# A change to a kernel

A Trainium2 kernel in Tile for eight cores. Each change is traced through the code before it is run; then its result is given, and at the end why.

## The inputs

From the reference program:

~~~python
kernel_name = 'mk_sandwich_d1_jaxref_r4_fad10a'
~~~

The reference program's inputs, by name, type and shape, before any split over the cores:

~~~text
L0_attn_x: bfloat16 [4, 1024, 256]
L0_attn_Wc_down: bfloat16 [256, 128]
L0_attn_Wq_up: bfloat16 [128, 256]
L0_attn_Wkv_up: bfloat16 [128, 32]
L0_attn_Wc_proj: bfloat16 [256, 256]
L0_ffn_centroids: bfloat16 [8, 256]
L0_ffn_ln_g: bfloat16 [8, 256]
L0_ffn_ln_b: bfloat16 [8, 256]
L0_ffn_W1: bfloat16 [8, 256, 1024]
L0_ffn_b1: bfloat16 [8, 1024]
L0_ffn_W2: bfloat16 [8, 1024, 256]
L0_ffn_b2: bfloat16 [8, 256]
~~~

## The kernel

This version passes the check below. Parts that the changes do not touch are left out, as marked.

~~~python
import contextlib
import ml_dtypes
import numpy as np
from concourse import mybir
import concourse.bass as bass
from concourse.libnrt import ArmIdentity
from concourse.kernels.custom_comms.operand import get_peer_info
dt = mybir.dt
AF = mybir.ActivationFunctionType
ALU = mybir.AluOpType
ET = mybir.EngineType
AX = mybir.AxisListType
F32, F16, BF = dt.float32, dt.float16, dt.bfloat16
EPS = 1e-5
GROUPS = [[0, 1], [2, 3]]
CAP = 64
NOV = 3
RANGE2 = 256.0
HIGH = 100000
AHEAD = 2
def input_shard_spec():
    return {"L0_attn_x": (("core_a", "core_b"), None, None)}
def _tables():
    p = np.arange(128)
    ident = np.eye(128)
    upper = (p[:, None] < p[None, :]).astype(np.float64)
    ones = np.ones((128, 128))
    iota = np.tile(np.arange(896)[None], (128, 1))
    blocks = np.zeros((128, 512))
    for e in range(8):
        blocks[e, 64 * e:64 * e + 64] = 1
    cols = np.stack([p + 128 * s for s in range(5)] + [0 * p, 640 + (p % 64), 0 * p, 0 * p, 0 * p], 1)
    const_d = np.tile((512 - 64 - 64 * np.arange(8))[None], (128, 1))
    t16 = np.concatenate([ident, upper, ones, iota, blocks, cols, const_d, p[:, None]], 1).astype(np.float16)
    offs = {}
    o = 0
    for n, w in (("ident", 128), ("upper", 128), ("ones", 128), ("iota", 896), ("blocks", 512), ("cols", 10), ("const_d", 8), ("pcol", 1)):
        offs[n] = (o, w)
        o += w
    tok = np.array([2 * (i % 64) + i // 64 for i in range(128)])
    mask = np.stack([(tok[:, None] <= 2 * np.arange(64)[None] + a) for a in range(2)]).astype(np.float16) * np.float16(65504)
    col = np.arange(-768, 1024)
    tok2 = 128 * (col // 128) + tok[col % 128]
    mask2 = np.stack([np.where(tok2[None] <= 2 * p[:, None] + a, 0.0, -1e30) for a in range(2)]).astype(ml_dtypes.bfloat16)
    return t16, offs, mask, mask2
def kernel(tc, ins, outs):
    nc = tc.nc
    out = outs[0]
    x = ins["L0_attn_x"]
    t16, offs, mask_np, mask2_np = _tables()
    d_t16 = nc.inline_tensor(t16, name="k_t16")
    d_mask = nc.inline_tensor(mask_np, name="k_mask")
    d_mask2 = nc.inline_tensor(mask2_np, name="k_mask2")
    with contextlib.ExitStack() as es:
        cst = es.enter_context(tc.tile_pool(name="cst", bufs=1))
        wk = es.enter_context(tc.tile_pool(name="wk", bufs=2))
        pp = es.enter_context(tc.tile_pool(name="pp", bufs=13))
        ps_s = es.enter_context(tc.tile_pool(name="ps_s", bufs=2, space=bass.MemoryType.PSUM))
        ps_v = es.enter_context(tc.tile_pool(name="ps_v", bufs=1, space=bass.MemoryType.PSUM))
        ps_w = es.enter_context(tc.tile_pool(name="ps_w", bufs=2, space=bass.MemoryType.PSUM))
        pro_es = contextlib.ExitStack()
        pro = pro_es.enter_context(tc.tile_pool(name="pro", bufs=1))
        def psum_v(dtype=F32):
            return ps_v.tile([128, 1024 if dtype == F32 else 2048], dtype, name="v", tag="v")
        PVs = [None, None]
        def psum_s():
            return ps_s.tile([128, 2, 512], F32, name="s", tag="s")
        def psum_w(dtype=F32):
            return ps_w.tile([128, 512 if dtype == F32 else 1024], dtype, name="w", tag="w")
        xt = pro.tile([128, 4, 2, 256], BF, name="xt")
        def load_x(j, eng):
            eng.dma_start(out=xt[:, j], in_=x[0, 256 * j:256 * j + 256, :].rearrange("(p s) d -> p s d", s=2))
        T16 = cst.tile([128, t16.shape[1]], F16, name="T16")
        wc = cst.tile([128, 2, 128], BF, name="wc")
        wq = cst.tile([128, 256], BF, name="wq")
        wkv = cst.tile([128, 32], BF, name="wkv")
# ... lines 77 to 87 left out
        mask = cst.tile([128, 64], F16, name="mask")
        xo = cst.tile([128, 4, 256], BF, name="xo")
        mask2 = pro.tile([128, 1792], BF, name="mask2")
        wp = cst.tile([128, 2, 256], BF, name="wp")
        cen = cst.tile([8, 256], BF, name="cen")
        lng = cst.tile([128, 256], BF, name="lng")
        lnb = cst.tile([128, 256], BF, name="lnb")
        b2 = cst.tile([128, 256], BF, name="b2")
        b1 = cst.tile([128, 1024], BF, name="b1")
        W1 = cst.tile([128, 8, 2, 1024], BF, name="W1")
        W2 = cst.tile([128, 8, 8, 256], BF, name="W2")
        mhalf = cst.tile([128, 8], F32, name="mhalf")
        nc.gpsimd.memset(mhalf[:], -0.5)
        wqp = cst.tile([128, 16, 32], BF, name="wqp")
        wkp = cst.tile([128, 4, 32], BF, name="wkp")
        v_sb = cst.tile([128, 8, 32], F16, name="v_sb")
        def zero(t):
            nc.gpsimd.memset(t.bitcast(dt.uint32), 0)
        zero(wkp[:].rearrange("p r c -> p (r c)"))
# ... lines 107 to 118 left out
        for dst, key in ((lng, "ln_g"), (lnb, "ln_b"), (b2, "b2"), (b1, "b1")):
# ... lines 120 to 122 left out
        for e in range(0, 8, 2):
            nc.sync.dma_start(out=W2[:, e:e + 2], in_=ins["L0_ffn_W2"][e:e + 2].rearrange("e (k p) d -> p e k d", p=128))
        def tab(n, rows=128):
            o, w = offs[n]
            return T16[0:rows, o:o + w]
        ident, upper, ones = tab("ident"), tab("upper"), tab("ones")
        xn = pro.tile([128, 4, 2, 256], F16, name="xn")
        xnT = pro.tile([128, 2, 4, 256], F16, name="xnT")
        latT = pro.tile([128, 4, 256], F16, name="latT")
        kT = cst.tile([128, 1024], F16, name="kT")
        qT = cst.tile([128, 4, 512], F16, name="qT")
        sqk = pro.tile([32, 1024], BF, name="sqk")
        sqq = pro.tile([128, 4, 512], BF, name="sqq")
        mv1 = cst.tile([128, 4, 2, 2], F32, name="mv1")
        rs1 = cst.tile([128, 4, 2], F32, name="rs1")
        latv = latT[:].rearrange("l j t -> l (j t)").rearrange("l (b c) -> l b c", c=128)
        def rsqrt(dst, src, on_act):
            if on_act:
                nc.scalar.activation(dst, src, AF.Ln)
                nc.scalar.activation(dst, dst, AF.Exp, scale=-0.5)
            else:
                n = src.shape[-1]
                nc.gpsimd.tensor_tensor(out=dst, in0=src, in1=mhalf[:, 0:n], op=ALU.pow)
        def copy(dst, src, on_act):
            if on_act:
                nc.scalar.copy(out=dst, in_=src)
            else:
                nc.vector.tensor_copy(out=dst, in_=src)
        def pro_stats(j, on_act):
            st = wk.tile([128, 2, 6], F32, name="st")
            for s in range(2):
                nc.vector.bn_stats(out=st[:, s], in_=xt[:, j, s])
            for s in range(2):
                nc.vector.bn_aggr(out=mv1[:, j, s], in_=st[:, s])
            nc.vector.tensor_scalar(rs1[:, j], mv1[:, j, :, 1], EPS, None, op0=ALU.add)
            rsqrt(rs1[:, j], rs1[:, j], on_act)
        def pro_norm(j):
            for s in range(2):
                nc.vector.tensor_scalar(xn[:, j, s], xt[:, j, s], mv1[:, j, s, 0:1], rs1[:, j, s:s + 1], op0=ALU.subtract, op1=ALU.mult)
        def pro_xT(j, act):
            pT = psum_w(F16)
            for k in range(2):
                for s in range(2):
                    nc.tensor.transpose(pT[:, (2 * k + s) * 128:(2 * k + s) * 128 + 128], xn[:, j, s, 128 * k:128 * k + 128], ident)
            for k in range(2):
                src = pT[:, 256 * k:256 * k + 256].rearrange("p (s h c) -> p h s c", s=2, h=2)
                dst = xnT[:, k, j].rearrange("p (h s c) -> p h s c", h=2, s=2)
                copy(dst, src, act and k == 0)
        def pro_lat(j, act):
            pl = psum_w()
            for k in range(2):
                nc.tensor.matmul(pl[:, 0:256], wc[:, k], xnT[:, k, j], start=(k == 0), stop=(k == 1))
            copy(latT[:, j], pl[:, 0:256], act)
        def pro_kv(j, act):
            pk = psum_w()
            nc.tensor.matmul(pk[:, 0:256], wkp[:].rearrange("p r c -> p (r c)"), latT[:, j], start=True, stop=True)
            for h in range(2):
                nc.tensor.matmul(pk[:, 256 + 16 * h:272 + 16 * h], latT[:, j, 128 * h:128 * h + 128], wkv[:, 16:32], start=True, stop=True)
            nc.vector.tensor_scalar(kT[:, 256 * j:256 * j + 256], pk[:, 0:256], kbias[:], None, op0=ALU.add)
            copy(v_sb[:, 2 * j:2 * j + 2, 1:17], pk[:, 256:288].rearrange("p (h c) -> p h c", h=2), act)
        def pro_q(jj, hg, act):
            pq = psum_w()
            for i in range(2):
                g = 2 * hg + i
                nc.tensor.matmul(pq[:, 256 * i:256 * i + 256], wqp[:, 4 * g:4 * g + 4].rearrange("p h c -> p (h c)"),
                                 latv[:, 4 * jj:4 * jj + 4, bass.ds(par * 64, 64)], start=True, stop=True)
            copy(qT[:, 2 * hg:2 * hg + 2, 256 * jj:256 * jj + 256], pq[:, 0:512].rearrange("p (g c) -> p g c", g=2), act)
        def squares_k():
            nc.vector.tensor_tensor(out=sqk[:], in0=kT[0:32], in1=kT[0:32], op=ALU.mult)
        def squares_q(jj):
            nc.vector.tensor_tensor(out=sqq[:, :, 256 * jj:256 * jj + 256], in0=qT[:, :, 256 * jj:256 * jj + 256], in1=qT[:, :, 256 * jj:256 * jj + 256], op=ALU.mult)
        def chunks(grp):
            q0, w = 128 * grp[0], 128 * len(grp)
            for kb in range(2 * grp[-1] + 2):
                c0 = max(q0, 64 * kb)
                n = q0 + w - c0
                gpc = 2 if n > 128 else 4
                for g0 in range(0, 4, gpc):
                    for rp in range(2):
                        yield kb, c0, n, gpc, g0, rp
        def score_exp(P, ch):
            kb, c0, n, gpc, g0, rp = ch
            sc = psum_s()
            for gi in range(gpc):
                for ri in range(2):
                    r = 2 * rp + ri
                    nc.tensor.matmul(sc[:, ri, gi * n:(gi + 1) * n], kT[32 * r:32 * r + 32, 128 * kb:128 * kb + 128],
                                     qT[32 * r:32 * r + 32, g0 + gi, c0:c0 + n], start=True, stop=True)
            nc.scalar.activation(P[:, :, 0:gpc * n], sc[:, :, 0:gpc * n], AF.Exp, scale=0.25)
        def newP():
            return pp.tile([128, 2, 512], F16, name="P", tag="P")
        def diag_mask(P, ch):
            kb, c0, n, gpc, g0, rp = ch
            if c0 == 64 * kb:
                pview = P[:, :, 0:gpc * n].rearrange("p r (g c) -> p r g c", g=gpc)
                nc.vector.tensor_tensor(out=pview[:, :, :, 0:64], in0=pview[:, :, :, 0:64],
                                        in1=mask[:].unsqueeze(1).unsqueeze(1).to_broadcast([128, 2, gpc, 64]), op=ALU.min)
        def add_values(pair, grp):
# ... lines 221 to 225 left out
            PV = PVs[gi_]
# ... lines 227 to 233 left out
        cT = cst.tile([128, 2, 8], BF, name="cT")
        gT = cst.tile([128, 2, 8], F32, name="gT")
        bT = cst.tile([128, 2, 8], F32, name="bT")
        def small_tables():
            pc = psum_w(BF)
            for k in range(2):
                for i, src in enumerate((cen, lng, lnb)):
                    nc.tensor.transpose(pc[:, 16 * i + 8 * k:16 * i + 8 * k + 8], src[0:8, 128 * k:128 * k + 128], identb[:])
            for i, dst in enumerate((cT, gT, bT)):
                nc.vector.tensor_copy(out=dst[:], in_=pc[:, 16 * i:16 * i + 16].rearrange("p (k e) -> p k e", k=2))
        def pairs(grp):
            chs = list(chunks(grp))
            return [(chs[i], chs[i + 1]) for i in range(0, len(chs), 2)]
# ... lines 247 to 250 left out
        kbias = cst.tile([128, 1], F32, name="kbias")
        nc.vector.tensor_reduce(out=kbias[:], in_=ident.rearrange("p (r c) -> p r c", r=4)[:, :, 16:17].rearrange("p r c -> p (r c)"), axis=AX.X, op=ALU.add)
        sel32 = cst.tile([128, 1], F32, name="sel32")
        nc.vector.tensor_reduce(out=sel32[:], in_=ident.rearrange("p (r c) -> p r c", r=4)[:, :, 0:16], axis=AX.XY, op=ALU.add)
        sel = cst.tile([128, 1], BF, name="sel")
        nc.vector.tensor_copy(out=sel[:], in_=sel32[:])
        ident32 = cst.tile([128, 128], F32, name="ident32")
        nc.gpsimd.tensor_copy(out=ident32[:], in_=ident)
        identb = cst.tile([8, 8], BF, name="identb")
# ... lines 260 to 279 left out
        A, B = GROUPS
        pairsA, pairsB = pairs(A), pairs(B)
        def scored(pair):
            res = []
            for ch in pair:
                P = newP()
                score_exp(P, ch)
                diag_mask(P, ch)
                res.append((P, ch))
            return tuple(res)
        def attend(todo, grp):
            prev = None
            for pair in todo:
                cur = scored(pair)
                if prev:
                    add_values(prev, grp)
                prev = cur
            return prev
        with tc.manual_schedule(engines={ET.PE}), tc.high_priority(offset=HIGH):
# ... lines 299 to 302 left out
        with tc.manual_schedule(engines={ET.PE}), tc.high_priority(offset=HIGH):
# ... lines 304 to 312 left out
        nm = wk.tile([128, 2], F32, name="nm")
# ... lines 314 to 318 left out
        nmr = wk.tile([1, 2], F32, name="nmr")
        nc.vector.tensor_reduce(out=nmr[:], in_=pnt[0:1, 0:256].rearrange("p (a b) -> p a b", a=2), axis=AX.X, op=ALU.max)
        safe = cst.tile([1, 1], dt.int32, name="safe")
        nc.vector.tensor_scalar(safe[:], nmr[:, 0:1], nmr[:, 1:2], RANGE2, op0=ALU.mult, op1=ALU.is_le)
        ok = nc.values_load(safe[0:1, 0:1], engines=[ET.PE, ET.Activation, ET.DVE, ET.Pool, ET.SP], min_val=0, max_val=1)
        with tc.If(ok == 0):
            nc.sync.dma_start(out=mask2[:], in_=d_mask2[bass.ds(par, 1)].rearrange("o p c -> (o p) c"))
            with tc.For_i(0, 4) as j:
                mrow = wk.tile([128, 4, 128], F16, name="mrow", bufs=1)
                nc.vector.memset(mrow[:], 0.0)
                mq = wk.tile([128, 4, 128], F16, name="mq", bufs=1)
                nc.vector.tensor_copy(out=mq[:], in_=qT[:, :, bass.ds(j * 128, 128)])
                mm = wk.tile([128, 1024], BF, name="mm", bufs=1)
# ... lines 332 to 341 left out
                for g in range(4):
                    nc.tensor.transpose(pm[:, 128 * g:128 * g + 128], mrow[:, g], ident)
                nc.vector.tensor_tensor(out=mq[:], in0=pm[:, 0:512].rearrange("p (g c) -> p g c", g=4), in1=mq[:], op=ALU.add)
                nc.vector.tensor_copy(out=qT[:, :, bass.ds(j * 128, 128)], in_=mq[:])
            add_values(attend(pairsA, A), A)
            for pair in ahead:
# ... lines 348 to 351 left out
        late = es.enter_context(tc.tile_pool(name="late", bufs=1))
# ... lines 353 to 356 left out
        W1x = late.tile([128, NOV, 2, 1024], BF, name="W1x")
        W2x = late.tile([128, NOV, 8, 256], BF, name="W2x")
        c32 = cst.tile([128, 10], F32, name="c32")
        tail = [False]
        flip = [0]
        wn = [0]
        spare = []
        def evac(dst, src, relu=False):
            flip[0] ^= 1
            if tail[0] and flip[0]:
                if relu:
                    nc.scalar.activation(dst, src, AF.Relu)
                else:
                    nc.scalar.copy(out=dst, in_=src)
            elif relu:
                nc.vector.tensor_scalar(dst, src, 0.0, None, op0=ALU.max)
            else:
                nc.vector.tensor_copy(out=dst, in_=src)
        def work():
            wn[0] += 1
            if tail[0] and wn[0] % 3:
                if not spare:
                    sc = psum_s()
                    spare.extend([sc[:, 0], sc[:, 1]])
                return spare.pop(0)
            return psum_w()
        nsl = 512 + CAP * NOV
        ne = CAP * NOV
        V = [{}, {}]
        def front(gi_, grp):
            nt = len(grp)
            PV = PVs[gi_]
            small = psum_v if tail[0] else psum_w
            G = f"g{gi_}"
            t_sb = cst.tile([128, nt, 256], F32, name="t_" + G)
            xln = cst.tile([128, nt, 256], F16, name="xln_" + G)
            xn4 = cst.tile([128, nt, 256], F16, name="xn4_" + G)
            OH = cst.tile([128, nt, 8], F16, name="OH_" + G)
            cc = cst.tile([128, nt], F32, name="cc_" + G)
            idx = cst.tile([128, nt], F32, name="idx_" + G)
            yu = wk.tile([128, 4, 256], F16, name="yu", bufs=1)
            for hb in range(2):
                if tail[0] and hb == 0:
                    nc.scalar.mul(out=yu[:, 0:2], in_=PV[:, 0:2], mul=1.0 / 256)
                else:
                    nc.vector.tensor_scalar(yu[:, 2 * hb:2 * hb + 2], PV[:, 2 * hb:2 * hb + 2], 1.0 / 256, None, op0=ALU.mult)
            yield
            pu = small(F16)
            for t in range(nt):
# ... lines 406 to 408 left out
            rden = wk.tile([128, nt, 16], F32, name="rden", bufs=1)
            nc.vector.reciprocal(rden[:], puv[:, :, :, 0])
            y = wk.tile([128, nt, 16, 16], F16, name="y", bufs=1)
# ... lines 412 to 419 left out
            yT = wk.tile([128, 2 * nt, 128], F16, name="yT", bufs=1)
# ... lines 421 to 423 left out
            st2 = wk.tile([128, nt, 6], F32, name="st2")
            mv2 = wk.tile([128, nt, 2], F32, name="mv2")
            rs2 = wk.tile([128, nt], F32, name="rs2")
# ... lines 427 to 436 left out
            st3 = wk.tile([128, nt, 6], F32, name="st3")
            mv3 = wk.tile([128, nt, 2], F32, name="mv3")
            ve3 = wk.tile([128, 2, nt], F32, name="ve3")
            rs3 = wk.tile([128, 2, nt], F32, name="rs3")
# ... lines 441 to 460 left out
            xT = wk.tile([128, 4, 128], F16, name="xT", bufs=1)
# ... lines 462 to 467 left out
            lg = wk.tile([128, nt, 8], F32, name="lg")
            nc.vector.tensor_copy(out=lg[:], in_=plg[:, 0:8 * nt].rearrange("p (t e) -> p t e", e=8))
            ix = wk.tile([128, nt, 8], dt.uint32, name="ix")
            mx = wk.tile([128, nt, 8], F32, name="mx")
# ... lines 472 to 477 left out
                nc.vector.tensor_scalar(OH[:, t], tab("iota")[:, 0:8], idx[:, t:t + 1], None, op0=ALU.is_equal)
# ... lines 479 to 487 left out
            slot = cst.tile([128, nt], F32, name="slot_" + G)
            rk = wk.tile([128, 2, nt], F32, name="rk")
            tmp = wk.tile([128, nt, 8], F32, name="tmp")
            nc.vector.tensor_tensor(out=tmp[:], in0=OH[:], in1=prk[:, 0:8 * nt].rearrange("p (t e) -> p t e", e=8), op=ALU.mult)
            nc.vector.tensor_reduce(out=rk[:, 0], in_=tmp[:], axis=AX.X, op=ALU.add)
            cnt = wk.tile([128, 8], F32, name="cnt")
            nc.vector.tensor_copy(out=cnt[:], in_=prk[:, 8 * nt:8 * nt + 8])
            novf = wk.tile([128, 8], F32, name="novf")
            nc.vector.tensor_scalar(novf[:], cnt[:], float(CAP), None, op0=ALU.is_gt)
            for k in range(2, NOV + 1):
                nc.vector.scalar_tensor_tensor(novf[:], cnt[:], float(CAP * k), novf[:], op0=ALU.is_gt, op1=ALU.add)
            incl = wk.tile([128, 8], F32, name="incl")
            nc.vector.tensor_tensor_scan(incl[:], ones[:, 0:8], novf[:], 0.0, op0=ALU.mult, op1=ALU.add)
            exi = cst.tile([1, 8], dt.int32, name="exi_" + G)
            exc = wk.tile([128, NOV, 8], F32, name="exc")
            exf = cst.tile([128, NOV], F32, name="exf_" + G)
            nc.vector.tensor_tensor(out=exc[:], in0=incl[:].unsqueeze(1).to_broadcast([128, NOV, 8]),
                                    in1=tab("iota")[:, 0:NOV].unsqueeze(2).to_broadcast([128, NOV, 8]), op=ALU.is_le)
            nc.vector.tensor_reduce(out=exf[:], in_=exc[:], axis=AX.X, op=ALU.add)
            nc.vector.tensor_scalar(exf[:], exf[:], 7.0, None, op0=ALU.min)
            nc.vector.tensor_copy(out=exi[:, 0:NOV], in_=exf[0:1])
            for k in range(NOV):
                ex = nc.sync.value_load(exi[0:1, k:k + 1], min_val=0, max_val=7)
                nc.sync.dma_start(out=W1x[:, k], in_=ins["L0_ffn_W1"][bass.ds(ex, 1)].rearrange("o (k p) f -> p (o k) f", p=128))
                nc.sync.dma_start(out=W2x[:, k], in_=ins["L0_ffn_W2"][bass.ds(ex, 1)].rearrange("o (k p) d -> p (o k) d", p=128))
            V[gi_].update(locals())
            dd = wk.tile([128, 8], F32, name="dd")
            nc.vector.tensor_tensor(out=dd[:], in0=incl[:], in1=novf[:], op=ALU.subtract)
            nc.vector.scalar_tensor_tensor(dd[:], dd[:], float(CAP), tab("const_d"), op0=ALU.mult, op1=ALU.add)
            tmp2 = wk.tile([128, nt, 8], F32, name="tmp2")
            nc.vector.tensor_tensor(out=tmp2[:], in0=OH[:], in1=dd[:].unsqueeze(1).to_broadcast([128, nt, 8]), op=ALU.mult)
            nc.vector.tensor_reduce(out=rk[:, 1], in_=tmp2[:], axis=AX.X, op=ALU.add)
            nc.vector.scalar_tensor_tensor(slot[:], rk[:, 0], float(CAP), rk[:, 1], op0=ALU.is_ge, op1=ALU.mult)
            nc.vector.tensor_tensor(out=slot[:], in0=slot[:], in1=rk[:, 0], op=ALU.add)
            nc.vector.scalar_tensor_tensor(slot[:], idx[:], float(CAP), slot[:], op0=ALU.mult, op1=ALU.add)
            V[gi_].update(locals())
            yield
        def dispatch(gi_, grp):
            nt = len(grp)
            v = V[gi_]
            slot, exf, xn4 = v["slot"], v["exf"], v["xn4"]
            Pm = late.tile([128, nt, nsl], F16, name="Pm")
            for t in range(nt):
                nc.vector.tensor_scalar(Pm[:, t], tab("iota")[:, 0:nsl], slot[:, t:t + 1], None, op0=ALU.is_equal)
            oho = late.tile([128, NOV, CAP], F16, name="oho")
            nc.vector.tensor_tensor(out=oho[:], in0=exf[:].unsqueeze(2).to_broadcast([128, NOV, CAP]),
                                    in1=tab("pcol").unsqueeze(1).to_broadcast([128, NOV, CAP]), op=ALU.is_equal)
            ohf = oho[:].rearrange("p k c -> p (k c)")
            yield
            yield
            xs = late.tile([128, 2, nsl], F16, name="xs")
            for k in range(2):
                pd = work()
                for t in range(nt):
                    nc.tensor.matmul(pd[:, 0:512], xn4[:, t, 128 * k:128 * k + 128], Pm[:, t, 0:512], start=(t == 0), stop=(t == nt - 1))
                nc.vector.tensor_tensor(out=xs[:, k, 0:512].rearrange("p (e c) -> p e c", e=8), in0=pd[:, 0:512].rearrange("p (e c) -> p e c", e=8),
                                        in1=gT[:, k].unsqueeze(2).to_broadcast([128, 8, 64]), op=ALU.mult)
                nc.vector.tensor_tensor(out=xs[:, k, 0:512], in0=xs[:, k, 0:512], in1=bx[:, k], op=ALU.add)
                yield
            ne = CAP * NOV
            pg = work()
            for k in range(2):
                nc.tensor.matmul(pg[:, ne * k:ne * k + ne], lng[:, 128 * k:128 * k + 128], ohf, start=True, stop=True)
            gx = wk.tile([128, 2 * ne], F32, name="gx", bufs=1)
            evac(gx[:], pg[:, 0:2 * ne])
            pd = work()
            for k in range(2):
                for t in range(nt):
                    nc.tensor.matmul(pd[:, ne * k:ne * k + ne], xn4[:, t, 128 * k:128 * k + 128], Pm[:, t, 512:nsl], start=(t == 0), stop=(t == nt - 1))
            xe = wk.tile([128, 2 * ne], F32, name="xe", bufs=1)
            nc.vector.tensor_tensor(out=xe[:], in0=pd[:, 0:2 * ne], in1=gx[:], op=ALU.mult)
            pb = work()
            for k in range(2):
                nc.tensor.matmul(pb[:, ne * k:ne * k + ne], lnb[:, 128 * k:128 * k + 128], ohf, start=True, stop=True)
            nc.vector.tensor_tensor(out=xs[:, :, 512:nsl], in0=pb[:, 0:2 * ne].rearrange("p (k c) -> p k c", k=2), in1=xe[:].rearrange("p (k c) -> p k c", k=2), op=ALU.add)
            yield
            V[gi_].update(locals())
        def begin(gi_):
            V[gi_]["hT"] = late.tile([128, 8, nsl], F16, name="hT")
            V[gi_]["ysb"] = late.tile([128, 6, 256], F16, name="ysb", bufs=2)
        def fixed(gi_, grp):
            v = V[gi_]
            xs, hT, ysb = v["xs"], v["hT"], v["ysb"]
            for f in range(8):
                ph = work()
                nc.tensor.matmul(ph[:, 0:512], b1[:, 128 * f:128 * f + 128], tab("blocks"), start=True, stop=False, skip_group_check=True)
                for e in range(8):
                    for k in range(2):
                        nc.tensor.matmul(ph[:, 64 * e:64 * e + 64], W1[:, e, k, 128 * f:128 * f + 128], xs[:, k, 64 * e:64 * e + 64],
                                         start=False, stop=(k == 1), skip_group_check=True)
                    if e == 3:
                        yield
                evac(hT[:, f, 0:512], ph[:, 0:512], relu=True)
                yield
            for ep in range(4):
                py2 = work()
                nc.tensor.matmul(py2[:, 0:256], tab("blocks")[:, 128 * ep:128 * ep + 128], b2[:], start=True, stop=False, skip_group_check=True)
                for f in range(8):
                    for i in range(2):
                        e = 2 * ep + i
                        nc.tensor.matmul(py2[64 * i:64 * i + 64, 0:256], hT[:, f, 64 * e:64 * e + 64], W2[:, e, f], start=False, stop=(f == 7), skip_group_check=True)
                    if f == 3:
                        yield
                evac(ysb[:, ep], py2[:, 0:256])
                yield
        def extra(gi_, grp):
            v = V[gi_]
            xs, hT, ysb, ohf = v["xs"], v["hT"], v["ysb"], v["ohf"]
            for f0 in range(0, 8, 2):
                ph = work()
                for f in range(f0, f0 + 2):
                    o = ne * (f - f0)
                    nc.tensor.matmul(ph[:, o:o + ne], b1[:, 128 * f:128 * f + 128], ohf, start=(f == f0), stop=False, skip_group_check=True)
                    for b in range(NOV):
                        for k in range(2):
                            nc.tensor.matmul(ph[:, o + 64 * b:o + 64 * b + 64], W1x[:, b, k, 128 * f:128 * f + 128], xs[:, k, 512 + 64 * b:576 + 64 * b],
                                             start=False, stop=(k == 1), skip_group_check=True)
                evac(hT[:, f0:f0 + 2, 512:nsl], ph[:, 0:2 * ne].rearrange("p (f c) -> p f c", f=2), relu=True)
                yield
            for b0 in range(0, NOV, 2):
                nb = min(2, NOV - b0)
                py2 = work()
                nc.tensor.matmul(py2[0:64 * nb, 0:256], ohf[:, 64 * b0:64 * (b0 + nb)], b2[:], start=True, stop=False, skip_group_check=True)
                for f in range(8):
                    for i in range(nb):
                        o = 512 + 64 * (b0 + i)
                        nc.tensor.matmul(py2[64 * i:64 * i + 64, 0:256], hT[:, f, o:o + 64], W2x[:, b0 + i, f], start=False, stop=(f == 7), skip_group_check=True)
                evac(ysb[0:64 * nb, 4 + b0 // 2], py2[0:64 * nb, 0:256])
            yield
        def unsort(gi_, grp):
            nt = len(grp)
            v = V[gi_]
            slot = v["slot"]
            psl = work()
            for t in range(nt):
                dg = wk.tile([128, 128], F16, name="dg")
                nc.vector.tensor_scalar(dg[:], ident, slot[:, t:t + 1], None, op0=ALU.mult)
                nc.tensor.matmul(psl[:, 128 * t:128 * t + 128], ones, dg[:], start=True, stop=True)
            srow = late.tile([128, 128 * nt], F16, name="srow", bufs=2)
            evac(srow[:], psl[:, 0:128 * nt])
            PT = late.tile([128, 6, 128 * nt], F16, name="PT", bufs=2)
            for s in range(4):
                nc.vector.tensor_scalar(PT[:, s], srow[:], c32[:, s:s + 1], None, op0=ALU.is_equal)
            nc.vector.tensor_scalar(PT[:, 4], srow[:], c32[:, 4:5], None, op0=ALU.is_equal)
            nc.vector.tensor_scalar(PT[0:64, 5], srow[0:64], c32[0:64, 6:7], None, op0=ALU.is_equal)
            yield
            V[gi_].update(locals())
        def finish(gi_, grp):
            nt = len(grp)
            G = f"g{gi_}"
            v = V[gi_]
            PT, ysb, xln, cc, t_sb = v["PT"], v["ysb"], v["xln"], v["cc"], v["t_sb"]
            og = cst.tile([128, nt, 256], BF, name="og_" + G)
            pm = work()
            mv4 = wk.tile([128, nt, 2], F32, name="mv4")
            rs4 = wk.tile([128, nt], F32, name="rs4")
            c4 = wk.tile([128, nt], F32, name="c4")
            for t in range(nt):
                dst = pm[:, 256 * t:256 * t + 256]
                nc.tensor.matmul(dst, ident, xln[:, t], start=True, stop=False)
                for s in range(5):
                    nc.tensor.matmul(dst, PT[:, s, 128 * t:128 * t + 128], ysb[:, s], start=False, stop=False)
                nc.tensor.matmul(dst, PT[0:64, 5, 128 * t:128 * t + 128], ysb[0:64, 5], start=False, stop=True)
            st4 = wk.tile([128, nt, 6], F32, name="st4")
            for t in range(nt):
                nc.vector.bn_stats(out=st4[:, t], in_=pm[:, 256 * t:256 * t + 256])
                nc.vector.bn_aggr(out=mv4[:, t], in_=st4[:, t])
            nc.vector.tensor_scalar(rs4[:], mv4[:, :, 1], EPS, None, op0=ALU.add)
            rsqrt(rs4[:], rs4[:], tail[0])
            yield
            yield
            nc.vector.tensor_tensor(out=c4[:], in0=mv4[:, :, 0], in1=rs4[:], op=ALU.mult)
            nc.vector.tensor_tensor(out=c4[:], in0=c4[:], in1=cc[:], op=ALU.add)
            w4 = wk.tile([128, nt, 256], F32, name="w4", bufs=1)
            for t in range(nt):
                nc.vector.tensor_scalar(w4[:, t], pm[:, 256 * t:256 * t + 256], rs4[:, t:t + 1], c4[:, t:t + 1], op0=ALU.mult, op1=ALU.subtract)
                nc.vector.tensor_tensor(out=og[:, t], in0=w4[:, t], in1=t_sb[:, t], op=ALU.add)
            yield
            every = evs[gi_]
            with tc.collective(replica_groups=[list(range(8))], shared_outs=[every[:]], sems=1, alternate_barrier_sems=True) as col:
                (recv,) = col.sems
                for arm in tc.SwitchCoreId([ET.Pool], n=128):
                    r = arm.logical % 8
                    root = by_logical[arm.logical - r]
                    if r != 0:
                        pi = get_peer_info(arm.pa, root.pa)
                        col.remote_dma(every[:, r].rearrange("p t d -> p (t d)"), og[:].rearrange("p t d -> p (t d)"), remote_sem=recv, pid=pi.peer_pid, routing_id=pi.peer_routing_id, dma_engine_mask=pi.peer_dma_mask)
                    else:
                        col.wait_entry_barrier(synchronizes=[every[:]])
                        tot = sum(bin(get_peer_info(by_logical[arm.logical + k].pa, root.pa).peer_dma_mask).count("1") for k in range(1, 8))
                        col.wait_inc(recv, tot, acquire=[every[:]])
            ov = out.rearrange("b (j p s) d -> p b s j d", j=4, s=2)
            oeng = nc.scalar if gi_ else nc.sync
            for t, j in enumerate(grp):
                oeng.dma_start(out=ov[:, 0, 0, j], in_=og[:, t])
            for r in range(1, 8):
                (oeng if r % 2 else nc.sync).dma_start(out=ov[:, r // 2, r % 2, grp[0]:grp[-1] + 1], in_=every[:, r])
        evs = []
        for i, grp in enumerate(GROUPS):
            if i == 0:
                every = late.tile([128, 8, len(grp), 256], BF, name="every")
                zero(every[:].rearrange("p r t d -> p (r t d)"))
            evs.append(every)
        nc.vector.tensor_copy(out=c32[:], in_=tab("cols"))
        bx = late.tile([128, 2, 512], F16, name="bx")
        nc.gpsimd.tensor_copy(out=bx[:].rearrange("p k (e c) -> p k e c", e=8), in_=bT[:].unsqueeze(3).to_broadcast([128, 2, 8, 64]))
        fA = front(0, A)
        next(fA)
        with tc.manual_schedule(engines={ET.PE}), tc.high_priority(offset=HIGH):
            for pair in pairsB[AHEAD:]:
                ahead.append(scored(pair))
                add_values(ahead.pop(0), B)
            while ahead:
                add_values(ahead.pop(0), B)
        def run(*gens):
            for g in gens:
                for _ in g:
                    pass
        run(fA, dispatch(0, A))
        tail[0] = True
        begin(0)
        run(extra(0, A), fixed(0, A))
        with tc.high_priority(offset=HIGH):
            run(front(1, B))
        begin(1)
        with tc.high_priority(offset=HIGH // 2):
            run(dispatch(1, B))
        with tc.high_priority(offset=HIGH // 4):
            run(unsort(0, A), finish(0, A))
        run(fixed(1, B), extra(1, B), unsort(1, B), finish(1, B))
~~~

## The check

Each version is built for the chip and then run in the instruction-level simulator with its race detector on. The run must end, and the outputs must be finite and agree with the reference within bounds. A version can fail by a data race, a semaphore race, a deadlock, NaN or inf, wrong values, a read of memory that it has not written, or a refusal by the build. The simulator fills memory that was never written with NaN and refuses most reads of bytes that still belong to an earlier tile. Tile gives a tile its slot at its first write; tiles of one tag take their slots in the order in which the code first writes them, while other ready work may be reordered; a deadlock over slots is found when the kernel is built. The race detector takes semaphore waits and drains, with what follows from them, as order. Queue order serves between TensorE's matmuls and transposes, except in the row-tile case below; on another engine it does not order a compute instruction's write after an earlier compute instruction's read, whatever the distance. It also counts as data races, when nothing orders them, two engines on one PSUM bank and 32-partition quadrant, reads included; two matmuls from different row tiles of one tiling mode into one bank and quadrant; and two Pool instructions in which different Q7 cores both read or both write the same 16 partitions, the cores being counted from each operand's start partition. A wait on an engine's compute instruction covers its earlier compute instructions. Most reads of SBUF or PSUM bytes last written under another tensor's name are refused, padding included.

## Change 1, to the kernel above

~~~diff
--- before.py
+++ after.py
@@ -29,12 +29,17 @@
     blocks = np.zeros((128, 512))
     for e in range(8):
         blocks[e, 64 * e:64 * e + 64] = 1
-    cols = np.stack([p + 128 * s for s in range(5)] + [0 * p, 640 + (p % 64), 0 * p, 0 * p, 0 * p], 1)
+    row = np.array([32 * (e % 4) + e // 4 for e in range(8)])
+    perm = np.zeros((128, 128))
+    perm[np.arange(8), row] = 1
+    blocks2 = np.zeros((128, 512))
+    blocks2[row] = blocks[:8]
+    cols = np.stack([p + 128 * s for s in range(5)] + [576 + p], 1)
     const_d = np.tile((512 - 64 - 64 * np.arange(8))[None], (128, 1))
-    t16 = np.concatenate([ident, upper, ones, iota, blocks, cols, const_d, p[:, None]], 1).astype(np.float16)
+    t16 = np.concatenate([ident, upper, ones, iota, blocks, cols, const_d, p[:, None], perm, blocks2], 1).astype(np.float16)
     offs = {}
     o = 0
-    for n, w in (("ident", 128), ("upper", 128), ("ones", 128), ("iota", 896), ("blocks", 512), ("cols", 10), ("const_d", 8), ("pcol", 1)):
+    for n, w in (("ident", 128), ("upper", 128), ("ones", 128), ("iota", 896), ("blocks", 512), ("cols", 6), ("const_d", 8), ("pcol", 1), ("perm", 128), ("blocks2", 512)):
         offs[n] = (o, w)
         o += w
     tok = np.array([2 * (i % 64) + i // 64 for i in range(128)])
@@ -354,16 +359,15 @@
         for k in range(128):
             a = ArmIdentity(k, n=128)
             by_logical[a.logical] = a
-        W1x = late.tile([128, NOV, 2, 1024], BF, name="W1x")
-        W2x = late.tile([128, NOV, 8, 256], BF, name="W2x")
-        c32 = cst.tile([128, 10], F32, name="c32")
+        WxA = late.tile([128, NOV, 4, 1024], BF, name="Wx")
+        c32 = cst.tile([128, 6], F32, name="c32")
         tail = [False]
         flip = [0]
         wn = [0]
         spare = []
-        def evac(dst, src, relu=False):
+        def evac(dst, src, relu=False, dve=False):
             flip[0] ^= 1
-            if tail[0] and flip[0]:
+            if tail[0] and flip[0] and not dve:
                 if relu:
                     nc.scalar.activation(dst, src, AF.Relu)
                 else:
@@ -388,6 +392,10 @@
             PV = PVs[gi_]
             small = psum_v if tail[0] else psum_w
             G = f"g{gi_}"
+            if gi_:
+                Wx = [[pp.tile([128, 1024], BF, name="P", tag="P") for _ in range(4)] for _ in range(NOV)]
+            else:
+                Wx = [[WxA[:, b, i] for i in range(4)] for b in range(NOV)]
             t_sb = cst.tile([128, nt, 256], F32, name="t_" + G)
             xln = cst.tile([128, nt, 256], F16, name="xln_" + G)
             xn4 = cst.tile([128, nt, 256], F16, name="xn4_" + G)
@@ -506,10 +514,14 @@
             nc.vector.tensor_reduce(out=exf[:], in_=exc[:], axis=AX.X, op=ALU.add)
             nc.vector.tensor_scalar(exf[:], exf[:], 7.0, None, op0=ALU.min)
             nc.vector.tensor_copy(out=exi[:, 0:NOV], in_=exf[0:1])
+            nc.vector.tensor_copy(out=exi[:, NOV:NOV + 1], in_=incl[0:1, 7:8])
             for k in range(NOV):
                 ex = nc.sync.value_load(exi[0:1, k:k + 1], min_val=0, max_val=7)
-                nc.sync.dma_start(out=W1x[:, k], in_=ins["L0_ffn_W1"][bass.ds(ex, 1)].rearrange("o (k p) f -> p (o k) f", p=128))
-                nc.sync.dma_start(out=W2x[:, k], in_=ins["L0_ffn_W2"][bass.ds(ex, 1)].rearrange("o (k p) d -> p (o k) d", p=128))
+                for i in range(2):
+                    nc.sync.dma_start(out=Wx[k][i][:, :], in_=ins["L0_ffn_W1"][bass.ds(ex, 1), 128 * i:128 * i + 128].rearrange("o p f -> p (o f)"))
+                for i in range(2):
+                    nc.sync.dma_start(out=Wx[k][2 + i][:, :].rearrange("p (k d) -> p k d", k=4),
+                                      in_=ins["L0_ffn_W2"][bass.ds(ex, 1), 512 * i:512 * i + 512].rearrange("o (k p) d -> p (o k) d", p=128))
             V[gi_].update(locals())
             dd = wk.tile([128, 8], F32, name="dd")
             nc.vector.tensor_tensor(out=dd[:], in0=incl[:], in1=novf[:], op=ALU.subtract)
@@ -526,16 +538,16 @@
             nt = len(grp)
             v = V[gi_]
             slot, exf, xn4 = v["slot"], v["exf"], v["xn4"]
-            Pm = late.tile([128, nt, nsl], F16, name="Pm")
+            Pm = late.tile([128, nt, nsl], F16, name="Pm", bufs=2)
             for t in range(nt):
                 nc.vector.tensor_scalar(Pm[:, t], tab("iota")[:, 0:nsl], slot[:, t:t + 1], None, op0=ALU.is_equal)
-            oho = late.tile([128, NOV, CAP], F16, name="oho")
+            oho = late.tile([128, NOV, CAP], F16, name="oho", bufs=2)
             nc.vector.tensor_tensor(out=oho[:], in0=exf[:].unsqueeze(2).to_broadcast([128, NOV, CAP]),
                                     in1=tab("pcol").unsqueeze(1).to_broadcast([128, NOV, CAP]), op=ALU.is_equal)
             ohf = oho[:].rearrange("p k c -> p (k c)")
             yield
             yield
-            xs = late.tile([128, 2, nsl], F16, name="xs")
+            xs = late.tile([128, 2, 512], F16, name="xs")
             for k in range(2):
                 pd = work()
                 for t in range(nt):
@@ -544,75 +556,95 @@
                                         in1=gT[:, k].unsqueeze(2).to_broadcast([128, 8, 64]), op=ALU.mult)
                 nc.vector.tensor_tensor(out=xs[:, k, 0:512], in0=xs[:, k, 0:512], in1=bx[:, k], op=ALU.add)
                 yield
-            ne = CAP * NOV
-            pg = work()
-            for k in range(2):
-                nc.tensor.matmul(pg[:, ne * k:ne * k + ne], lng[:, 128 * k:128 * k + 128], ohf, start=True, stop=True)
-            gx = wk.tile([128, 2 * ne], F32, name="gx", bufs=1)
-            evac(gx[:], pg[:, 0:2 * ne])
-            pd = work()
-            for k in range(2):
-                for t in range(nt):
-                    nc.tensor.matmul(pd[:, ne * k:ne * k + ne], xn4[:, t, 128 * k:128 * k + 128], Pm[:, t, 512:nsl], start=(t == 0), stop=(t == nt - 1))
-            xe = wk.tile([128, 2 * ne], F32, name="xe", bufs=1)
-            nc.vector.tensor_tensor(out=xe[:], in0=pd[:, 0:2 * ne], in1=gx[:], op=ALU.mult)
-            pb = work()
-            for k in range(2):
-                nc.tensor.matmul(pb[:, ne * k:ne * k + ne], lnb[:, 128 * k:128 * k + 128], ohf, start=True, stop=True)
-            nc.vector.tensor_tensor(out=xs[:, :, 512:nsl], in0=pb[:, 0:2 * ne].rearrange("p (k c) -> p k c", k=2), in1=xe[:].rearrange("p (k c) -> p k c", k=2), op=ALU.add)
-            yield
             V[gi_].update(locals())
         def begin(gi_):
-            V[gi_]["hT"] = late.tile([128, 8, nsl], F16, name="hT")
+            V[gi_]["hT"] = late.tile([128, 8, 512], F16, name="hT")
             V[gi_]["ysb"] = late.tile([128, 6, 256], F16, name="ysb", bufs=2)
+        nbT = late.tile([128, 4, 8], F32, name="nbT")
+        bsel = late.tile([128, 4, 8, 32], BF, name="bsel")
+        b2p = late.tile([128, 256], F16, name="b2p")
+        def fold_b1():
+            zero(bsel[:].rearrange("p f e c -> p (f e c)"))
+            pb = psum_w(BF)
+            for i in range(4):
+                nc.tensor.transpose(pb[:, 8 * i:8 * i + 8], b1[0:8, 256 * i:256 * i + 128], identb[:])
+            pbv = pb[:, 0:32].rearrange("p (f e) -> p f e", e=8)
+            nc.vector.tensor_scalar(nbT[:], pbv, -1.0, None, op0=ALU.mult)
+            for g in range(2):
+                nc.vector.tensor_copy(out=bsel[:, :, 4 * g:4 * g + 4, g], in_=pbv[:, :, 4 * g:4 * g + 4])
+            p2 = psum_w()
+            nc.tensor.matmul(p2[:, 0:256], tab("perm"), b2[:], start=True, stop=False, skip_group_check=True)
+            for i in range(4):
+                for g in range(2):
+                    for c in range(4):
+                        nc.tensor.matmul(p2[32 * c:32 * c + 32, 0:256], bsel[:, i, c + 4 * g], W2[:, c + 4 * g, 2 * i],
+                                         start=False, stop=(i == 3 and g == 1), skip_group_check=True)
+            nc.vector.tensor_copy(out=b2p[:], in_=p2[:, 0:256])
         def fixed(gi_, grp):
             v = V[gi_]
             xs, hT, ysb = v["xs"], v["hT"], v["ysb"]
             for f in range(8):
                 ph = work()
-                nc.tensor.matmul(ph[:, 0:512], b1[:, 128 * f:128 * f + 128], tab("blocks"), start=True, stop=False, skip_group_check=True)
+                if f % 2:
+                    nc.tensor.matmul(ph[:, 0:512], b1[:, 128 * f:128 * f + 128], tab("blocks"), start=True, stop=False, skip_group_check=True)
                 for e in range(8):
                     for k in range(2):
                         nc.tensor.matmul(ph[:, 64 * e:64 * e + 64], W1[:, e, k, 128 * f:128 * f + 128], xs[:, k, 64 * e:64 * e + 64],
-                                         start=False, stop=(k == 1), skip_group_check=True)
-                    if e == 3:
-                        yield
-                evac(hT[:, f, 0:512], ph[:, 0:512], relu=True)
+                                         start=(f % 2 == 0 and e == 0 and k == 0), stop=(k == 1), skip_group_check=True)
+                if f % 2:
+                    nc.scalar.activation(hT[:, f, 0:512], ph[:, 0:512], AF.Relu)
+                else:
+                    nc.vector.tensor_tensor(out=hT[:, f, 0:512].rearrange("p (e c) -> p e c", e=8), in0=ph[:, 0:512].rearrange("p (e c) -> p e c", e=8),
+                                            in1=nbT[:, f // 2].unsqueeze(2).to_broadcast([128, 8, 64]), op=ALU.max)
                 yield
             for ep in range(4):
                 py2 = work()
-                nc.tensor.matmul(py2[:, 0:256], tab("blocks")[:, 128 * ep:128 * ep + 128], b2[:], start=True, stop=False, skip_group_check=True)
+                nc.tensor.matmul(py2[:, 0:256], tab("blocks2")[:, 128 * ep:128 * ep + 128], b2p[:], start=True, stop=False, skip_group_check=True)
                 for f in range(8):
                     for i in range(2):
                         e = 2 * ep + i
                         nc.tensor.matmul(py2[64 * i:64 * i + 64, 0:256], hT[:, f, 64 * e:64 * e + 64], W2[:, e, f], start=False, stop=(f == 7), skip_group_check=True)
-                    if f == 3:
-                        yield
                 evac(ysb[:, ep], py2[:, 0:256])
                 yield
-        def extra(gi_, grp):
+        def extra(gi_, grp, b0, nb, dve=False):
             v = V[gi_]
-            xs, hT, ysb, ohf = v["xs"], v["hT"], v["ysb"], v["ohf"]
-            for f0 in range(0, 8, 2):
+            nt = len(grp)
+            ysb, xn4, Pm, Wx = (v[k] for k in ("ysb", "xn4", "Pm", "Wx"))
+            ohb = v["ohf"][:, 64 * b0:64 * (b0 + nb)]
+            n = 64 * nb
+            xsx = wk.tile([128, 2, 128], F16, name="xsx", bufs=1)
+            hTx = wk.tile([128, 8, 128], F16, name="hTx", bufs=1)
+            s0 = 512 + 64 * b0
+            pg = work()
+            for i, src in enumerate((lng, lnb)):
+                for k in range(2):
+                    nc.tensor.matmul(pg[:, n * (2 * i + k):n * (2 * i + k + 1)], src[:, 128 * k:128 * k + 128], ohb, start=True, stop=True)
+            gx = wk.tile([128, 2, 2, 128], F32, name="gx", bufs=1)
+            evac(gx[:, :, :, 0:n], pg[:, 0:4 * n].rearrange("p (i k c) -> p i k c", i=2, k=2), dve=dve)
+            pd = work()
+            for k in range(2):
+                for t in range(nt):
+                    nc.tensor.matmul(pd[:, n * k:n * k + n], xn4[:, t, 128 * k:128 * k + 128], Pm[:, t, s0:s0 + n], start=(t == 0), stop=(t == nt - 1))
+            xe = wk.tile([128, 2, 128], F32, name="xe", bufs=1)
+            nc.vector.tensor_tensor(out=xe[:, :, 0:n], in0=pd[:, 0:2 * n].rearrange("p (k c) -> p k c", k=2), in1=gx[:, 0, :, 0:n], op=ALU.mult)
+            nc.vector.tensor_tensor(out=xsx[:, :, 0:n], in0=xe[:, :, 0:n], in1=gx[:, 1, :, 0:n], op=ALU.add)
+            nf = 8 // nb
+            for f0 in range(0, 8, nf):
                 ph = work()
-                for f in range(f0, f0 + 2):
-                    o = ne * (f - f0)
-                    nc.tensor.matmul(ph[:, o:o + ne], b1[:, 128 * f:128 * f + 128], ohf, start=(f == f0), stop=False, skip_group_check=True)
-                    for b in range(NOV):
+                for f in range(f0, f0 + nf):
+                    o = n * (f - f0)
+                    nc.tensor.matmul(ph[:, o:o + n], b1[:, 128 * f:128 * f + 128], ohb, start=(f == f0), stop=False, skip_group_check=True)
+                    for b in range(nb):
                         for k in range(2):
-                            nc.tensor.matmul(ph[:, o + 64 * b:o + 64 * b + 64], W1x[:, b, k, 128 * f:128 * f + 128], xs[:, k, 512 + 64 * b:576 + 64 * b],
+                            nc.tensor.matmul(ph[:, o + 64 * b:o + 64 * b + 64], Wx[b0 + b][k][:, 128 * f:128 * f + 128], xsx[:, k, 64 * b:64 * b + 64],
                                              start=False, stop=(k == 1), skip_group_check=True)
-                evac(hT[:, f0:f0 + 2, 512:nsl], ph[:, 0:2 * ne].rearrange("p (f c) -> p f c", f=2), relu=True)
-                yield
-            for b0 in range(0, NOV, 2):
-                nb = min(2, NOV - b0)
-                py2 = work()
-                nc.tensor.matmul(py2[0:64 * nb, 0:256], ohf[:, 64 * b0:64 * (b0 + nb)], b2[:], start=True, stop=False, skip_group_check=True)
-                for f in range(8):
-                    for i in range(nb):
-                        o = 512 + 64 * (b0 + i)
-                        nc.tensor.matmul(py2[64 * i:64 * i + 64, 0:256], hT[:, f, o:o + 64], W2x[:, b0 + i, f], start=False, stop=(f == 7), skip_group_check=True)
-                evac(ysb[0:64 * nb, 4 + b0 // 2], py2[0:64 * nb, 0:256])
+                evac(hTx[:, f0:f0 + nf, 0:n], ph[:, 0:512].rearrange("p (f c) -> p f c", f=nf), relu=True, dve=dve)
+            py2 = work()
+            nc.tensor.matmul(py2[0:n, 0:256], ohb, b2[:], start=True, stop=False, skip_group_check=True)
+            for f in range(8):
+                for i in range(nb):
+                    nc.tensor.matmul(py2[64 * i:64 * i + 64, 0:256], hTx[:, f, 64 * i:64 * i + 64], Wx[b0 + i][2 + f // 4][:, 256 * (f % 4):256 * (f % 4) + 256], start=False, stop=(f == 7), skip_group_check=True)
+            evac(ysb[0:n, 4 + min(b0, 1)], py2[0:n, 0:256], dve=dve)
             yield
         def unsort(gi_, grp):
             nt = len(grp)
@@ -626,31 +658,39 @@
             srow = late.tile([128, 128 * nt], F16, name="srow", bufs=2)
             evac(srow[:], psl[:, 0:128 * nt])
             PT = late.tile([128, 6, 128 * nt], F16, name="PT", bufs=2)
-            for s in range(4):
-                nc.vector.tensor_scalar(PT[:, s], srow[:], c32[:, s:s + 1], None, op0=ALU.is_equal)
-            nc.vector.tensor_scalar(PT[:, 4], srow[:], c32[:, 4:5], None, op0=ALU.is_equal)
-            nc.vector.tensor_scalar(PT[0:64, 5], srow[0:64], c32[0:64, 6:7], None, op0=ALU.is_equal)
+            for s in range(6):
+                rows = 64 if s == 4 else 128
+                nc.vector.tensor_scalar(PT[0:rows, s], srow[0:rows], c32[0:rows, s:s + 1], None, op0=ALU.is_equal)
             yield
             V[gi_].update(locals())
+        def back(gi_, grp, last=False):
+            v = V[gi_]
+            PT, ysb, xln = v["PT"], v["ysb"], v["xln"]
+            if not last:
+                v["pm"] = psum_v()
+            for t in range(len(grp)):
+                dst = v["pm"][:, 512 * t:512 * t + 256]
+                cols = slice(128 * t, 128 * t + 128)
+                if last:
+                    nc.tensor.matmul(dst, PT[:, 5, cols], ysb[:, 5], start=False, stop=True, skip_group_check=True)
+                    continue
+                nc.tensor.matmul(dst, ident, xln[:, t], start=True, stop=False, skip_group_check=True)
+                for s in (4, 0, 1, 2, 3):
+                    rows = 64 if s == 4 else 128
+                    nc.tensor.matmul(dst, PT[0:rows, s, cols], ysb[0:rows, s], start=False, stop=(s == 3), skip_group_check=True)
+            yield
         def finish(gi_, grp):
             nt = len(grp)
             G = f"g{gi_}"
             v = V[gi_]
-            PT, ysb, xln, cc, t_sb = v["PT"], v["ysb"], v["xln"], v["cc"], v["t_sb"]
+            cc, t_sb, pm = v["cc"], v["t_sb"], v["pm"]
             og = cst.tile([128, nt, 256], BF, name="og_" + G)
-            pm = work()
             mv4 = wk.tile([128, nt, 2], F32, name="mv4")
             rs4 = wk.tile([128, nt], F32, name="rs4")
             c4 = wk.tile([128, nt], F32, name="c4")
-            for t in range(nt):
-                dst = pm[:, 256 * t:256 * t + 256]
-                nc.tensor.matmul(dst, ident, xln[:, t], start=True, stop=False)
-                for s in range(5):
-                    nc.tensor.matmul(dst, PT[:, s, 128 * t:128 * t + 128], ysb[:, s], start=False, stop=False)
-                nc.tensor.matmul(dst, PT[0:64, 5, 128 * t:128 * t + 128], ysb[0:64, 5], start=False, stop=True)
             st4 = wk.tile([128, nt, 6], F32, name="st4")
             for t in range(nt):
-                nc.vector.bn_stats(out=st4[:, t], in_=pm[:, 256 * t:256 * t + 256])
+                nc.vector.bn_stats(out=st4[:, t], in_=pm[:, 512 * t:512 * t + 256])
                 nc.vector.bn_aggr(out=mv4[:, t], in_=st4[:, t])
             nc.vector.tensor_scalar(rs4[:], mv4[:, :, 1], EPS, None, op0=ALU.add)
             rsqrt(rs4[:], rs4[:], tail[0])
@@ -660,7 +700,7 @@
             nc.vector.tensor_tensor(out=c4[:], in0=c4[:], in1=cc[:], op=ALU.add)
             w4 = wk.tile([128, nt, 256], F32, name="w4", bufs=1)
             for t in range(nt):
-                nc.vector.tensor_scalar(w4[:, t], pm[:, 256 * t:256 * t + 256], rs4[:, t:t + 1], c4[:, t:t + 1], op0=ALU.mult, op1=ALU.subtract)
+                nc.vector.tensor_scalar(w4[:, t], pm[:, 512 * t:512 * t + 256], rs4[:, t:t + 1], c4[:, t:t + 1], op0=ALU.mult, op1=ALU.subtract)
                 nc.vector.tensor_tensor(out=og[:, t], in0=w4[:, t], in1=t_sb[:, t], op=ALU.add)
             yield
             every = evs[gi_]
@@ -704,14 +744,25 @@
                 for _ in g:
                     pass
         run(fA, dispatch(0, A))
+        fold_b1()
         tail[0] = True
+        def nov(gi_):
+            return nc.values_load(V[gi_]["exi"][0:1, NOV:NOV + 1], engines=[ET.PE, ET.DVE], min_val=0, max_val=NOV)
+        novA = nov(0)
         begin(0)
-        run(extra(0, A), fixed(0, A))
+        run(fixed(0, A), extra(0, A, 0, 1))
         with tc.high_priority(offset=HIGH):
             run(front(1, B))
         begin(1)
         with tc.high_priority(offset=HIGH // 2):
             run(dispatch(1, B))
+        run(unsort(0, A), back(0, A))
+        novB = nov(1)
+        with tc.If(novA > 1):
+            run(extra(0, A, 1, 2, dve=True), back(0, A, last=True))
         with tc.high_priority(offset=HIGH // 4):
-            run(unsort(0, A), finish(0, A))
-        run(fixed(1, B), extra(1, B), unsort(1, B), finish(1, B))
+            run(finish(0, A))
+        run(fixed(1, B), extra(1, B, 0, 1), unsort(1, B), back(1, B))
+        with tc.If(novB > 1):
+            run(extra(1, B, 1, 2, dve=True), back(1, B, last=True))
+        run(finish(1, B))
~~~

### Trace

1. Hunks in order.
   - `_tables`: `cols` shrinks to 6 columns; `perm` and `blocks2` are appended with their offsets.
   - `W1x`/`W2x` become `WxA`; `c32` becomes [128,6]; `evac` gains `dve`.
   - `front`: `Wx` takes 12 tiles of tag "P" for group 1; `exi[NOV]` is written; four DMAs run per overflow block.
   - `dispatch`: `Pm` and `oho` get bufs=2, `xs` is [128,2,512], and the overflow part moves out.
   - `fold_b1` is new, with `nbT`, `bsel`, `b2p`. `fixed` uses max(h,-b) on even f.
   - `extra` takes (b0, nb). `unsort` puts block 0 at s=4 and blocks 1-2 at s=5. `back` is new, in `psum_v`. `finish` reads stride 512.
   - The driver adds two `tc.If` blocks on `novA`/`novB`.

2. Tables. Widths are 128·3+896+512+6+8+1+128+512 = 2447, and the concatenation order matches the offset list. `T16` is sized from `t16.shape[1]`. Its load is in left-out lines and is not guessed at. `c32` copies 6 columns from 6, and `576+p` reaches 703, which fp16 holds exactly.

3. Is the bias fold algebraically right? max(h,-b) = relu(h+b) - b, so W2ᵀb must return for even f. `b1[0:8, 256*i:256*i+128]` is chunk f=2i, and `W2[:, c+4*g, 2*i]` is the same chunk. For e=5 (c=1, g=1), column 1 of `bsel[:, i, 5]` holds b1, so the sum lands in row 32·1+1=33. `row[5]` = 32·1+1 = 33, so `perm` and `blocks2` agree. All 128 rows of `p2` come from the `perm` matmul with `start=True`, so `b2p` is finite throughout. The value is right.

4. PSUM bits in `p2`: the 128-column start matmul clears and sets all four quadrants, then the 32-column matmuls with `start=False` add. Output starts 0/32/64/96 are column tiles over the full K=128, so there is one row tile. The Trainium skill's TensorE page allows column tiles at those partitions. `bsel` is zeroed by `zero(bsel...)` on Pool, then DVE overwrites columns 0 and 1; Tile orders that pair. No unwritten byte remains.

5. PSUM bits in `fixed`, even f: only e=0, k=0 has start. It clears the whole bank and sets columns 0:64. At e=1, k=0 the bits of 64:128 are clear, so it overwrites; k=1 adds. At e=7 the same holds for 448:512. This is the shared-bank idiom in the PSUM page of the Trainium skill. The DVE max has one PSUM input and one SBUF input, which is legal.

6. `extra` with (0,1): n=64, nf=8, and `ph` fills 8·64=512 columns. With (1,2): n=128, nf=4, two trips, 512 each. `gx` uses 4n = 256 or 512. Every `[..., 0:n]` read was written in the same call. `pg` needs no accumulation, so its repeated starts are harmless. `Wx[..][2+f//4][:, 256*(f%4):]` for f=5 is tile 3, columns 256:512; the DMA put row 512+128·1+p there, which is f=5. Layout agrees.

7. Who writes the `ysb` and `PT` rows that are read? Block 0 writes `ysb[0:64, 4]`, and `back` reads 64 rows at s=4. Blocks 1-2 write `ysb[0:128, 5]`, since `4 + min(1,1)` is 5, and it is read only under `last`, inside the same If. `PT[0:64, 4]` and `PT[0:128, 5]` match. With nov ≤ 1 no token has a slot of 576 or above, so skipping loses nothing. The sum of `novf` over 256 tokens is at most 3, within `max_val=NOV`.

8. Does anything clear `pm` between `back` and its `last` call? `psum_v()` gives two private banks, and t=0 and t=1 occupy one each. The next `v` tile in code order is group 1's, after `finish(0, A)`. The first matmul per bank starts, the late one adds on set bits, and `stop` has no effect on the bits. `finish` reads afterwards at 512t. Front(1)'s `v` tiles precede `back(0, A)` in code, so no slot cycle appears there.

9. Lifetimes across groups. A's late `extra` runs after `dispatch(1, B)` and needs A's `Pm` and `ohf` (now bufs=2), `ysb` (bufs=2), `xn4` (per group) and `WxA` (own storage). B's weights take 12 of 13 "P" slots, 2048 B each as P has; their first writes follow all `add_values`. `xs` and `hT`, single-buffered, are last read by `fixed(0, A)`, before B's first writes. Each holds.

10. The If bodies: which engines? `novA` sits in PE and DVE registers only. `evac(..., dve=True)` skips ACT, the remaining lines are `nc.vector` and `nc.tensor`, and there is no DMA or Pool operation. `work()` may hand out half of an `sc` tile begun outside. With no unseen `work()` calls, the first body takes wn 22-26 (two whole pairs and one `w`), and the second starts at 44 with a half opened by `unsort`. Halves are separate banks, and Tile generates the semaphores at the join.

11. Space, since growth is about 5.9 KB and the margin looks small. Printed tiles, each rounded to 32 B:
    - `cst` 98368.
    - `pp` 13·2048 = 26624.
    - `late` 67456 (`WxA` 24576, `Pm` 5632, `hT` 8192, `every` 8192, `ysb` and `PT` 6144 each, the rest 8576).
    - `wk` 19840.

    The sum is 212288 against 208 KiB = 212992. It fits by 704 B if the left-out lines declare no further tile; `pro` shares the space of `late`, assuming it is closed first. This stays open by a thin margin.

12. Weighing. Values, bits, rows and lifetimes all close. The riskiest new access is the late accumulation into `pm` inside the If; it is closed by `v["pm"] = psum_v()` holding its own banks until `finish` reads, and by the If body staying on PE and DVE. The residual danger is the build: the thin margin, or an If on two engines. The forecast is a pass.

Verdict before the run: it passes the check (chance of passing: 73 in 100).

### Result

The version passed the check.

## Why change 1 passed

A near version deadlocked:

~~~text
concourse.bass_interp.DeadlockException: Deadlock detected!
Tile oho_1923 (needed by I-1924, InstTensorTensor from kernel.py::545) is waiting for a slot of tag 'oho' (without tag= or offset=, a tile's tag is its name) of pool 'late' (bufs=1); all of that tag's slots are held by oho_1404.
Tile Pm_1920 (needed by I-1921, InstTensorScalarPtr from kernel.py::543) is waiting for a slot of tag 'Pm' (without tag= or offset=, a tile's tag is its name) of pool 'late' (bufs=1); all of that tag's slots are held by Pm_1401.
[cut]
~~~

From that version to this one (the hunks that bear on the fault; one other is left out):

~~~diff
--- before.py
+++ after.py
@@ -539,8 +539,8 @@
             v = V[gi_]
             slot, exf, xn4 = v["slot"], v["exf"], v["xn4"]
-            Pm = late.tile([128, nt, nsl], F16, name="Pm")
+            Pm = late.tile([128, nt, nsl], F16, name="Pm", bufs=2)
             for t in range(nt):
                 nc.vector.tensor_scalar(Pm[:, t], tab("iota")[:, 0:nsl], slot[:, t:t + 1], None, op0=ALU.is_equal)
-            oho = late.tile([128, NOV, CAP], F16, name="oho")
+            oho = late.tile([128, NOV, CAP], F16, name="oho", bufs=2)
             nc.vector.tensor_tensor(out=oho[:], in0=exf[:].unsqueeze(2).to_broadcast([128, NOV, CAP]),
                                     in1=tab("pcol").unsqueeze(1).to_broadcast([128, NOV, CAP]), op=ALU.is_equal)
@@ -548,5 +548,5 @@
             yield
             yield
-            xs = late.tile([128, 2, nsl], F16, name="xs")
+            xs = late.tile([128, 2, 512], F16, name="xs")
             for k in range(2):
                 pd = work()
@@ -610,7 +610,9 @@
             v = V[gi_]
             nt = len(grp)
-            xs, hT, ysb, xn4, Pm, Wx = (v[k] for k in ("xs", "hT", "ysb", "xn4", "Pm", "Wx"))
+            ysb, xn4, Pm, Wx = (v[k] for k in ("ysb", "xn4", "Pm", "Wx"))
             ohb = v["ohf"][:, 64 * b0:64 * (b0 + nb)]
             n = 64 * nb
+            xsx = wk.tile([128, 2, 128], F16, name="xsx", bufs=1)
+            hTx = wk.tile([128, 8, 128], F16, name="hTx", bufs=1)
             s0 = 512 + 64 * b0
             pg = work()
@@ -626,5 +628,5 @@
             xe = wk.tile([128, 2, 128], F32, name="xe", bufs=1)
             nc.vector.tensor_tensor(out=xe[:, :, 0:n], in0=pd[:, 0:2 * n].rearrange("p (k c) -> p k c", k=2), in1=gx[:, 0, :, 0:n], op=ALU.mult)
-            nc.vector.tensor_tensor(out=xs[:, :, s0:s0 + n], in0=xe[:, :, 0:n], in1=gx[:, 1, :, 0:n], op=ALU.add)
+            nc.vector.tensor_tensor(out=xsx[:, :, 0:n], in0=xe[:, :, 0:n], in1=gx[:, 1, :, 0:n], op=ALU.add)
             nf = 8 // nb
             for f0 in range(0, 8, nf):
@@ -635,13 +637,12 @@
                     for b in range(nb):
                         for k in range(2):
-                            nc.tensor.matmul(ph[:, o + 64 * b:o + 64 * b + 64], Wx[b0 + b][k][:, 128 * f:128 * f + 128], xs[:, k, s0 + 64 * b:s0 + 64 * b + 64],
+                            nc.tensor.matmul(ph[:, o + 64 * b:o + 64 * b + 64], Wx[b0 + b][k][:, 128 * f:128 * f + 128], xsx[:, k, 64 * b:64 * b + 64],
                                              start=False, stop=(k == 1), skip_group_check=True)
-                evac(hT[:, f0:f0 + nf, s0:s0 + n], ph[:, 0:512].rearrange("p (f c) -> p f c", f=nf), relu=True, dve=dve)
+                evac(hTx[:, f0:f0 + nf, 0:n], ph[:, 0:512].rearrange("p (f c) -> p f c", f=nf), relu=True, dve=dve)
             py2 = work()
             nc.tensor.matmul(py2[0:n, 0:256], ohb, b2[:], start=True, stop=False, skip_group_check=True)
             for f in range(8):
                 for i in range(nb):
-                    o = s0 + 64 * i
-                    nc.tensor.matmul(py2[64 * i:64 * i + 64, 0:256], hT[:, f, o:o + 64], Wx[b0 + i][2 + f // 4][:, 256 * (f % 4):256 * (f % 4) + 256], start=False, stop=(f == 7), skip_group_check=True)
+                    nc.tensor.matmul(py2[64 * i:64 * i + 64, 0:256], hTx[:, f, 64 * i:64 * i + 64], Wx[b0 + i][2 + f // 4][:, 256 * (f % 4):256 * (f % 4) + 256], start=False, stop=(f == 7), skip_group_check=True)
             evac(ysb[0:n, 4 + min(b0, 1)], py2[0:n, 0:256], dve=dve)
             yield
~~~

The likeliest place to break is A's delayed overflow work. `extra(0, A, 1, 2, dve=True)` sits in `tc.If(novA > 1)`, after `dispatch(1, B)`. Its matmuls read A's `Pm[:, t, s0:s0 + n]` and `ohb`, a slice of A's `oho`. By then `dispatch(1, B)` has written B's tiles of the same two tags, so two generations are live at once. `bufs=2` on both gives each its own slot.

The near version kept one slot. Its message, which is cut, names both tags: `oho_1923` waits on `oho_1404`, and `Pm_1920` on `Pm_1401`. A tile is released only after all its accessors, and A's last ones stand in the If. The other half of the cycle is not in the message: likely the If, scheduled as one unit, could not go ahead of B's earlier writes.

`xs` had the same shape, since A's late `extra` wrote `xs[:, :, s0:s0 + n]` after B's `xs`. The message, which is cut, does not show it. Here `xsx` takes that role, and `xs` ends with `fixed(0, A)`.

In the kernel before the change, one slot sufficed: A's `Pm` was read only in `dispatch(0, A)`, and `ohf` last in `extra(0, A)`, all before `dispatch(1, B)`. The build found the deadlock, so no program reached a chip.

The trace in hindsight. The forecast was right. Step 9 decided it: A's late `extra` "needs A's `Pm` and `ohf` (now bufs=2)". It did not say that one slot would deadlock, and it left out `xsx` and `hTx`, which are reused in code order.

False: step 11's "growth is about 5.9 KB". The printed tiles grow by 1248 − 32 + 2048 + 2560 = 5824 B. Its total of 212288 B recounts correctly.

Step 3's "`b2p` is finite throughout" rested on the left-out load of `b2`. Step 10 assumed no unseen `work()` calls, and step 11 assumed no further tiles and that `pro` closes first. The pass settles that this version builds, including space and an If on PE and DVE; whether the body of either new If ran on these inputs is not shown. It settles nothing about a chip.

To carry over. When a reader of a single-buffered tile moves into a later `tc.If`, check every tag it reads or writes for a next generation first written before that If, and give the tag a second slot or the late work its own tile.
